# A change to a kernel

A Trainium2 kernel in raw Bass. Each change is traced through the code before it is run; then its result is given, and at the end why.

## The inputs

The reference program's inputs, by name, type and shape:

~~~text
x: float32 [2, 256, 128]
ctx_1024: float32 [2, 512, 128]
mask_1x1xSxS2_ik0: int32 [1, 1, 256, 512]
L0_attn_in_proj_weight: float32 [384, 128]
L0_attn_in_proj_bias: float32 [384]
L0_attn_rel_pos_keys: float32 [33, 128]
L0_attn_out_w: float32 [128, 128]
L0_attn_out_b: float32 [128]
L0_xattn_wq: float32 [128, 128]
L0_xattn_bq: float32 [128]
L0_xattn_wk: float32 [128, 128]
L0_xattn_bk: float32 [128]
L0_xattn_wv: float32 [128, 128]
L0_xattn_bv: float32 [128]
L0_xattn_wo: float32 [128, 128]
L0_xattn_bo: float32 [128]
L0_ffn_gate_w: float32 [128, 8]
L0_ffn_gate_b: float32 [8]
L0_ffn_w1: float32 [8, 128, 512]
L0_ffn_b1: float32 [8, 512]
L0_ffn_w2: float32 [8, 512, 128]
L0_ffn_b2: float32 [8, 128]
L0_ffn_ws1: float32 [128, 512]
L0_ffn_bs1: float32 [512]
L0_ffn_ws2: float32 [512, 128]
L0_ffn_bs2: float32 [128]
~~~

## The kernel

This version passes the check below. Parts that the changes do not touch are left out, as marked.

~~~python
from contextlib import ExitStack
import concourse.bass as bass
from concourse import mybir
F32 = mybir.dt.float32
F32R = mybir.dt.float32r
BF16 = mybir.dt.bfloat16
I32 = mybir.dt.int32
U32 = mybir.dt.uint32
ALU = mybir.AluOpType
ACT = mybir.ActivationFunctionType
AX = mybir.AxisListType
P = 128
B = 2
S = 256
SK = 512
H = 16
D = P // H
NT = B * S // P
QT = S // P
KT = SK // P
E = 8
EX = E + 1
HID = 512
HC = HID // P
GH = 4
NG = H // GH
QROWS = 32
KROWS = 2 + 3 * D
VROWS = 16
STEPS = B * NG
LN_EPS = 1e-5
HEAD_SCALE = float(D) ** -0.5
NEG = -1e9
LOWEST = -3.0e38
WARM = 24
KEEP = (8, 2, 3, 4, 2, 6, 3, 2, 6)
KEYS_FIRST = 3
SPLIT_FROM = 4
LAG = 4
AHEAD = 6
IN_STEPS = 15
REL = 16
PROJ_W = 4 * P
ROW = {}
_at = 0
for _name, _n in (("in_b", 3 * P), ("rel", 3 * D), ("out_b", P), ("bq", P), ("bv", P), ("bo", P),
                  ("gate_b", E), ("iota", E), ("e", 4), ("minus_half", 4)):
    ROW[_name] = (_at, _at + _n)
    _at += _n
ROW_N = _at
COL = {}
_at = 0
for _name, _n in (("ident", P), ("out_w", P), ("wq", P), ("wo", P), ("gate_w", E), ("b1", EX * HC), ("bk", 1)):
    COL[_name] = (_at, _at + _n)
    _at += _n
COL_N = _at
def decoder_layer(nc, x_t_w, x_tok, ctx_w, cols, rows, b2_rows, mask, w1, w2, heads, weights, out):
    with ExitStack() as ctx:
        def sb(name, shape, dt=F32):
            return ctx.enter_context(nc.sbuf_tensor(name, shape, dt))
        def sem(name):
            return ctx.enter_context(nc.semaphore(name))
        def views(region, *shapes):
            out, at = [], 0
            for shape in shapes:
                n = 1
                for k in shape:
                    n *= k
                v = region[:, at:at + n]
                names = "abcd"[:len(shape)]
                if len(shape) > 1:
                    v = v.rearrange(f"p ({' '.join(names)}) -> p {' '.join(names)}", **dict(zip(names, shape)))
                out.append(v)
                at += n
            assert at <= region.shape[1]
            return out
        region_p = sb("region_p", [P, 2 * GH * KT * S])
        region_m = sb("region_m", [P, QT * SK + B * PROJ_W])
        region_n = sb("region_n", [P, QT * SK])
        region_x = sb("region_x", [P, B * S + PROJ_W])
        region_j = sb("region_j", [P, 4 * SK // 2])
        region_b = sb("region_b", [P, NT * P])
        region_t = sb("region_t", [P, NT * P])
        [xw] = views(region_x, (B * S + PROJ_W,))
        kf, kh_, kl_, cw, qkkv, prod, xtok = views(
            region_p, (B * SK,), (B * SK,), (B * SK,), (B * SK + 2 * P,),
            (NT, PROJ_W), (B, B, QT * P),
            (NT, P))
        kh, kl = kh_.bitcast(F32R), kl_.bitcast(F32R)
        col = sb("col", [P, COL_N])
        row = sb("row", [P, ROW_N])
        b2r = sb("b2r", [EX, P])
        msk, bias_qkkv = views(region_m, (QT, SK), (B, PROJ_W))
        msk = msk.bitcast(I32)
        w1s = sb("w1s", [P, EX, HID])
        w2s = sb("w2s", [P, EX, HC, P])
        def rw(name):
            return row[:, ROW[name][0]:ROW[name][1]]
        def cl(name):
            return col[:, COL[name][0]:COL[name][1]]
        ident = cl("ident")
        sc = sb("sc", [P, B, B, QT * H])
        smax = sb("smax", [P, B, QT * H])
        sd = sb("sd", [P, B, B, QT * H])
        se = sb("se", [P, B, B, QT * H])
        ssum = sb("ssum", [P, B, QT * H])
        srec = sb("srec", [P, B, QT * H])
        sp_ = sb("sp_", [P, B, B, QT * H])
        [ones] = views(region_j, (B * SK,))
        att, att_t = views(region_x, (NT, P), (NT * P,))
        [xb] = views(region_b, (NT, P))
        res = sb("res", [P, NT, P])
        stats = sb("stats", [P, NT, 6])
        mv = sb("mv", [P, NT, 2])
        vare = sb("vare", [P, NT])
        rstd = sb("rstd", [P, NT])
        x1 = sb("x1", [P, NT, P])
        [x1b] = views(region_b, (NT, P))
        [x1_t] = views(region_t, (NT * P,))
        [gone] = views(region_n, (QT, SK))
        none_ = sb("none_", [P, QT])
        any_ = sb("any_", [P, QT])
        qsc = sb("qsc", [P, QT])
        big = sb("big", [P, QT])
        bqs = sb("bqs", [P, QT, P])
        mbias = sb("mbias", [P, QT, SK])
        mbias_t = sb("mbias_t", [P, KT, S], BF16)
        ident_b = sb("ident_b", [P, P], BF16)
        kx = sb("kx", [P, NG, GH, B * SK], F32R)
        vx = sb("vx", [P, B * KT, H, VROWS])
        qf = sb("qf", [P, NT, P])
        qx = sb("qx", [P, NT, H, QROWS])
        qx_t = sb("qx_t", [P, NG, NT * P], F32R)
        qm_t = sb("qm_t", [P, 2, S], F32R)
        junk = region_j[:, :].bitcast(BF16).rearrange("p (n k) -> p n k", n=4)
        rowmax = sb("rowmax", [P, NT, H])
        [pt] = views(region_p, (2 * GH, KT * S))
        orec = sb("orec", [P, QT, GH])
        att2, ot = views(region_x, (NT, P), (2, S))
        [att2_t, comb_t] = views(region_t, (S,), (S,))
        x2, x2_t = views(region_n, (NT, P), (B, S))
        logit = sb("logit", [P, NT, E])
        top = sb("top", [P, NT, 8])
        topi = sb("topi", [P, NT, 8], U32)
        topf = sb("topf", [P, NT, 2])
        gap = sb("gap", [P, NT])
        e2 = sb("e2", [P, NT])
        den = sb("den", [P, NT])
        gw = sb("gw", [P, NT, 2])
        hot = sb("hot", [P, NT, E])
        comb = sb("comb", [P, NT, EX])
        hs_first, acc, fin = views(region_m, (4, S), (B, S), (NT, P))
        spare = sb("spare", [P, HID], F32R)
        qx_flat = qx_t[:, :, :].rearrange("p a n -> p (a n)")
        x2h, x2l = [qx_flat[:, B * S * k:B * S * (k + 1)].rearrange("p (b n) -> p b n", b=B) for k in range(2)]
        [tmp] = views(region_j, (S,))
        h_high, h_low = [qx[:, 2 * k:2 * k + 2, :, :].bitcast(F32R).rearrange("p t h r -> p (t h r)")
                         .rearrange("p (u n) -> p u n", u=4) for k in range(2)]
        chunk = [kx[:, a, g, 0:HID] for a in range(NG) for g in range(GH)]
        chunk += [kx[:, a, g, SK:SK + HID] for a in range(NG - 1) for g in range(GH)]
        chunk += [qx_flat[:, (2 + k) * HID:(3 + k) * HID] for k in range(2)]
        chunk += [kx[:, NG - 1, g, SK:SK + HID] for g in range(GH)]
        chunk += [qm_t[:, :, :].rearrange("p k n -> p (k n)"), spare[:, :]]
        order = [E] + list(range(E))
        w_high, w_low = chunk[0::2], chunk[1::2]
        cb = pt[:, 0:4, :].rearrange("p s n -> p (s n)").rearrange("p (b e n) -> p b e n", b=B, e=E)
        hs_second = pt[:, 4, :].rearrange("p (u n) -> p u n", u=4)
        def hs(u):
            return (hs_first if u % 8 < 4 else hs_second)[:, u % 4, :]
        bank = [ctx.enter_context(nc.psum_tensor(f"bank{i}", [P, 512], F32)) for i in range(8)]
        turn = bank[7]
        in_bias, in_x_rest = sem("in_bias"), sem("in_x_rest")
        in_row, in_xw, in_cw, in_col = sem("in_row"), sem("in_xw"), sem("in_cw"), sem("in_col")
        in_x, in_mask, in_w1, in_w2, in_b2 = sem("in_x"), sem("in_mask"), sem("in_w1"), sem("in_w2"), sem("in_b2")
        ones_ready, in_ones, heads_done, kx_rows, out_done = sem("ones_ready"), sem("in_ones"), sem("heads_done"), sem("kx_rows"), sem("out_done")
        qkv_ready, qkv_taken = sem("qkv_ready"), sem("qkv_taken")
        sd_ready, se_ready = sem("sd_ready"), sem("se_ready")
        gone_ready, qx_pad = sem("gone_ready"), sem("qx_pad")
        wh_ready, wl_ready, x2t_ready, x2l_ready = (
            sem("wh_ready"), sem("wl_ready"), sem("x2t_ready"), sem("x2l_ready"))
        comb_stored = sem("comb_stored")
        cb_ready = [sem(f"cb_ready{j}") for j in range(E // 2)]
        high_by_v, high_by_a, low_by_v, low_by_g = sem("high_by_v"), sem("high_by_a"), sem("low_by_v"), sem("low_by_g")
        mul_done = sem("mul_done")
        att_ready = sem("att_ready")
        var_ready, rstd_ready = sem("var_ready"), sem("rstd_ready")
        x1_ready, xb_ready, x1b_ready = sem("x1_ready"), sem("xb_ready"), sem("x1b_ready")
        kt_ready, kt_taken = sem("kt_ready"), sem("kt_taken")
        v_ready, v_taken = sem("v_ready"), sem("v_taken")
        kx_zero_v, kx_zero_g, kx_zero_a, vx_pad = sem("kx_zero_v"), sem("kx_zero_g"), sem("kx_zero_a"), sem("vx_pad")
        kl_ready, identb_ready = sem("kl_ready"), sem("identb_ready")
        mbias_ready, mt_ready, mt_taken = sem("mbias_ready"), sem("mt_ready"), sem("mt_taken")
        qx_ready, qxt_ready, qxt_taken = sem("qx_ready"), sem("qxt_ready"), sem("qxt_taken")
        turn_full, turn_free = sem("turn_full"), sem("turn_free")
        s_ready, max_done, negmax_ready = sem("s_ready"), sem("max_done"), sem("negmax_ready")
        st_ready, exp_done = sem("st_ready"), sem("exp_done")
        pv_ready, pv_taken, pv_zero = sem("pv_ready"), sem("pv_taken"), sem("pv_zero")
        x2_ready, comb_ready = sem("x2_ready"), sem("comb_ready")
        gap_ready, e2_ready = sem("gap_ready"), sem("e2_ready")
        up_ready, gelu_done, down_done, acc_done = sem("up_ready"), sem("gelu_done"), sem("down_done"), sem("acc_done")
        fin_ready = sem("fin_ready")
        warm_ready = sem("warm_ready")
        v_chain, g_chain = sem("v_chain"), sem("g_chain")
        inside = {(0, 0): "att_t1", (0, 1): "out_w1", (1, 1): "x1_t1", (1, 2): "q1", (2, 0): "qt2", (2, 1): "qt3",
                  (6, 0): "att2_t0", (6, 1): "wo0", (7, 0): "x2_t0", (7, 1): "gate0", (7, 3): "o6"}
        for i in range(2, STEPS):
            inside[i, 2] = f"o{i - 2}"
        turns = ["att_t0", "out_w0", "x1_t0", "q0", "qm0"]
        for i in range(STEPS):
            turns += [inside[i, g] for g in range(GH) if (i, g) in inside]
            if i + 1 < STEPS:
                turns.append(f"qm{i + 1}")
        later = {1: "o7", 5: "att2_t1", 9: "wo1", 12: "b20", 16: "x2_t1", 20: "gate1", 27: "comb_t1",
                 41: "fin0", 48: "b21"}
        turns += ["comb_t0"] + [later[u] for u in sorted(later)] + ["fin1"]
        taken = {u + AHEAD - 1: what for u, what in later.items()}
        at = {what: u for u, what in taken.items()}
        turn_no = {what: k for k, what in enumerate(turns)}
        def full(what):
            return turn_no[what] + 1
        UNITS = B * EX * HC
        block = ctx.enter_context(nc.Block())
        def q_parts(b):
            parts = qx[:, 2 * b:2 * b + 2, :, 2:2 + 3 * D].rearrange("p t h (d j) -> p t h d j", j=3)
            return [qf[:, 2 * b:2 * b + 2, :].rearrange("p t (h d) -> p t h d", h=H)] + \
                [parts[:, :, :, :, j].bitcast(F32R) for j in range(3)]
        def score_bank(n):
            return bank[(0, 1, 4, 5)[n % 4]] if n < 2 * GH else bank[n % 2]
        @block.sync
        def _(sp):
            sp.dma_start(xw[:, 0:PROJ_W + P], x_t_w[:, 0:PROJ_W + P]).then_inc(in_xw, 16)
            sp.dma_start(xw[:, PROJ_W + P:], x_t_w[:, PROJ_W + P:]).then_inc(in_x_rest, 16)
            sp.dma_start(row[:, 0:ROW["out_b"][0]], rows[:, 0:ROW["out_b"][0]]).then_inc(in_bias, 16)
            sp.dma_start(cw[:, :], ctx_w).then_inc(in_cw, 16)
            sp.dma_start(row[:, ROW["out_b"][0]:], rows[:, ROW["out_b"][0]:]).then_inc(in_row, 16)
            sp.dma_start(col[:, :], cols).then_inc(in_col, 16)
            sp.dma_start(xtok[:, :, :], x_tok).then_inc(in_x, 16)
            sp.dma_start(msk[:, :, :], mask).then_inc(in_mask, 16)
            sp.wait_ge(ones_ready, 1)
            sp.wait_ge(kx_zero_v, 1)
            sp.wait_ge(kx_zero_a, 3)
            sp.wait_ge(kx_zero_g, 1)
            for g in range(GH):
                sp.dma_start(kx[32 * g:32 * g + 2, :, g, :].bitcast(F32),
                             ones[0:2, :].unsqueeze(1).broadcast_to([2, NG, B * SK])).then_inc(in_ones, 16)
            parts = heads.rearrange("h d j n -> (h d) j n")
            sp.wait_ge(kt_taken, 4)
            for j in (0, 2):
                sp.dma_start(parts[:, j, :], kh_[:, :]).then_inc(heads_done, 16)
            sp.wait_ge(kl_ready, 1)
            sp.dma_start(parts[:, 1, :], kl_[:, :]).then_inc(heads_done, 16)
            sp.wait_ge(heads_done, 16 * 3)
            for g in range(GH):
                sp.dma_start(kx[32 * g + 2:32 * g + KROWS, :, g, :].bitcast(F32),
                             heads.rearrange("(a g) d j n -> g (d j) a n", g=GH)[g]).then_inc(kx_rows, 16)
            sp.dma_start(w1s[:, :, :], w1).then_inc(in_w1, 16)
            sp.dma_start(b2r[:, :], b2_rows).then_inc(in_b2, 16)
            sp.dma_start(w2s[:, :, :, :], w2).then_inc(in_w2, 16)
            for b in range(B):
                sp.wait_ge(turn_free, full(f"comb_t{b}"))
                sp.dma_start(weights[b], comb_t[0:E, 0:S]).then_inc(comb_stored, 16)
                sp.wait_ge(comb_stored, 16 * (b + 1))
                sp.wait_ge(pv_ready, STEPS - 1)
                for e in range(0, E, 2):
                    if b:
                        sp.wait_ge(mul_done, e + 2)
                    sp.dma_start(cb[:, b, e:e + 2, :].rearrange("p e n -> p (e n)"),
                                 weights[b, e:e + 2, :].rearrange("e n -> (e n)").unsqueeze(0)
                                 .broadcast_to([P, 2 * S])).then_inc(cb_ready[e // 2], 16)
            for b in range(B):
                sp.wait_ge(fin_ready, b + 1)
                sp.dma_start(out[b].rearrange("(t p) d -> p t d", p=P), fin[:, 2 * b:2 * b + 2, :])\
                    .then_inc(out_done, 16)
            sp.wait_ge(out_done, 16 * B)
        @block.gpsimd
        def _(pool):
            pool.memset(ones[0:2, :], 1.0).then_inc(ones_ready, 1)
            pool.memset(kx[:, 2:4, :, :].bitcast(F32), 0.0).then_inc(kx_zero_g, 1)
            pool.wait_ge(in_row, 16)
            pool.wait_ge(in_x, 16)
            pool.tensor_tensor(xb[:, :, :], xtok[:, :, :], rw("out_b").unsqueeze(1).broadcast_to([P, NT, P]),
                               ALU.add).then_inc(xb_ready, 1)
            pool.wait_ge(in_mask, 16)
            pool.tensor_scalar(gone[:, :, :], msk[:, :, :], 0.0, None, ALU.is_equal).then_inc(gone_ready, 1)
            pool.wait_ge(kt_taken, 4)
            pool.tensor_tensor(kl[:, :], kf[:, :], kh[:, :].bitcast(F32), ALU.subtract).then_inc(kl_ready, 1)
            pool.memset(qx[:, :, :, 0:2], 0.0).then_inc(qx_pad, 1)
            pool.memset(qx[:, :, :, 2 + 3 * D:QROWS], 0.0).then_inc(qx_pad, 1)
            pool.memset(vx[:, :, :, D:D + 1], 1.0).then_inc(vx_pad, 1)
            pool.memset(vx[:, :, :, D + 1:VROWS], 0.0).then_inc(vx_pad, 1)
            pool.memset(comb[:, :, E:EX], 1.0).then_inc(vx_pad, 1)
            def inv_sqrt(k, t0):
                pool.wait_ge(var_ready, k)
                pool.tensor_tensor(rstd[:, t0:t0 + 2], vare[:, t0:t0 + 2], rw("minus_half")[:, 0:2], ALU.pow)\
                    .then_inc(rstd_ready, 1)
            def router_exp(b):
                pool.wait_ge(gap_ready, b + 1)
                pool.tensor_tensor(e2[:, 2 * b:2 * b + 2], rw("e")[:, 0:2], gap[:, 2 * b:2 * b + 2], ALU.pow)\
                    .then_inc(e2_ready, 1)
            def weights_low(m):
                pool.wait_ge(wh_ready, m + 1)
                src = w1s[:, order[m // 2], :] if m % 2 == 0 else \
                    w2s[:, order[m // 2], :, :].rearrange("p c n -> p (c n)")
                pool.tensor_tensor(w_low[m], src, w_high[m].bitcast(F32), ALU.subtract).then_inc(wl_ready, 1)
# ... lines 305 to 309 left out
            q_heads, high, high2, low = q_parts(1)
            pool.wait_ge(turn_free, full("q1"))
            pool.tensor_copy(high, q_heads).then_inc(g_chain, 1)
            pool.tensor_copy(high2, q_heads).then_inc(g_chain, 1)
            pool.wait_ge(g_chain, 2)
            pool.tensor_tensor(low, q_heads, high.bitcast(F32), ALU.subtract).then_inc(qx_ready, 1)
            for m in range(IN_STEPS):
                weights_low(m)
                if m == 10:
                    inv_sqrt(3, 0)
                if m == 13:
                    router_exp(0)
            for u in range(UNITS):
                if u % 2 == 0:
                    pool.wait_ge(high_by_v, u // 2 + 1)
                    if u >= 4:
                        pool.wait_ge(down_done, u - 3)
                    pool.tensor_tensor(h_low[:, u % 4, :], hs(u), h_high[:, u % 4, :].bitcast(F32),
                                       ALU.subtract).then_inc(low_by_g, 1)
                if u == at["wo1"] + 1:
                    inv_sqrt(4, 2)
                if u in (13, 17, 21):
                    weights_low(15 + (u - 13) // 4)
                if u == at["gate1"]:
                    router_exp(1)
                if u == at["fin0"] + 1:
                    inv_sqrt(5, 0)
            inv_sqrt(6, 2)
        @block.scalar
        def _(act):
            act.wait_ge(kx_zero_v, 1)
            act.activation(kx[:, 1, 0:2, :], kx[:, 0, 0:2, :].bitcast(F32), ACT.Copy).then_inc(kx_zero_a, 1)
            act.activation(kx[:, 1, 2:4, :], kx[:, 0, 0:2, :].bitcast(F32), ACT.Copy).then_inc(kx_zero_a, 1)
            act.activation(kx[:, 0, 2:4, :], kx[:, 0, 0:2, :].bitcast(F32), ACT.Copy).then_inc(kx_zero_a, 1)
            act.wait_ge(in_col, 16)
            for b in range(B):
                act.wait_ge(kt_ready, b + 1)
                act.activation(kf[:, b * SK:(b + 1) * SK], bank[4 + b][:, :], ACT.Identity, bias=cl("bk"))\
                    .then_inc(kt_taken, 1)
                act.activation(kh[:, b * SK:(b + 1) * SK], bank[4 + b][:, :], ACT.Identity, bias=cl("bk"))\
                    .then_inc(kt_taken, 1)
            def self_exp(t):
                act.wait_ge(sd_ready, t + 1)
                act.activation(se[:, t, :, :], sd[:, t, :, :], ACT.Exp, scale=HEAD_SCALE).then_inc(se_ready, 1)
            def take(what, dst, src):
                act.wait_ge(turn_full, full(what))
                act.activation(dst, src, ACT.Copy).then_inc(turn_free, 1)
            def weights_high(m):
                src = w1s[:, order[m // 2], :] if m % 2 == 0 else \
                    w2s[:, order[m // 2], :, :].rearrange("p c n -> p (c n)")
                act.activation(w_high[m], src, ACT.Copy).then_inc(wh_ready, 1)
            def take_x2(b):
                act.wait_ge(turn_full, full(f"x2_t{b}"))
                act.activation(x2_t[:, b, :], turn[:, 0:S], ACT.Copy).then_inc(x2t_ready, 1)
                act.activation(x2h[:, b, :], turn[:, 0:S], ACT.Copy).then_inc(turn_free, 1)
            def unit_high(u):
                act.wait_ge(gelu_done, u + 1)
                if u >= 4:
                    act.wait_ge(down_done, u - 3)
                act.activation(h_high[:, u % 4, :], hs(u), ACT.Copy).then_inc(high_by_a, 1)
            def take_values(i):
                if i >= 2:
                    act.wait_ge(turn_full, full(f"o{i - 2}"))
                act.wait_ge(pv_ready, i + 1)
                act.activation(ot[:, i % 2, :], bank[6][:, 0:S], ACT.Copy).then_inc(pv_taken, 1)
            self_exp(0)
            take("att_t0", att_t[:, 0:S], turn[:, 0:S])
            for half in range(2):
                act.wait_ge(mt_ready, half + 1)
                act.activation(mbias_t[:, 2 * half:2 * half + 2, :].rearrange("p k q -> p (k q)"),
                               bank[1 + 2 * half][:, :], ACT.Copy).then_inc(mt_taken, 1)
            take("x1_t0", x1_t[:, 0:S], turn[:, 0:S])
            self_exp(1)
            for pair in range(2):
                act.wait_ge(qxt_ready, pair + 1)
                act.activation(qx_t[:, 2 * pair:2 * pair + 2, 0:S],
                               bank[2 + pair][:, :].rearrange("p (a q) -> p a q", a=2), ACT.Copy)\
                    .then_inc(qxt_taken, 1)
            for i in range(STEPS):
                for g in range(GH):
                    n = GH * i + g
                    act.wait_ge(st_ready, n + 1)
                    if i >= 2:
                        act.wait_ge(pv_ready, i - 1)
                    pair = 2 + 2 * (n % 2)
                    for j in range(2):
                        act.activation(pt[:, n % (2 * GH), 512 * j:512 * j + 512], bank[pair + j][:, :], ACT.Exp)\
                            .then_inc(exp_done, 1)
                    if g == 0 and i >= 2:
                        take_values(i - 2)
                    what = inside.get((i, g))
                    if what == "att_t1":
                        take(what, att_t[:, S:2 * S], turn[:, 0:S])
                    if what == "x1_t1":
                        take(what, x1_t[:, S:2 * S], turn[:, 0:S])
                    if what in ("qt2", "qt3"):
                        pair = int(what[2]) - 2
                        take(what, qx_t[:, 2 * pair:2 * pair + 2, S:2 * S],
                             turn[:, :].rearrange("p (a q) -> p a q", a=2))
                    if what == "att2_t0":
                        take(what, att2_t[:, :], turn[:, 0:S])
                    if what == "x2_t0":
                        take_x2(0)
                    m = GH * (i - SPLIT_FROM) + g
                    if m == 0:
                        act.wait_ge(in_w1, 16)
                        act.wait_ge(in_w2, 16)
                    if 0 <= m < IN_STEPS:
                        weights_high(m)
                    if (i, g) == (STEPS - 1, 2):
                        take_values(STEPS - 2)
            for u in range(UNITS):
                e, hc = order[u // HC % EX], u % HC
                act.wait_ge(up_ready, u + 1)
                if u >= 8:
                    act.wait_ge(low_by_v if u % 2 else low_by_g, (u - 8) // 2 + 1)
                act.activation(hs(u), bank[u % 4][:, 0:S], ACT.Gelu,
                               bias=col[:, COL["b1"][0] + e * HC + hc:COL["b1"][0] + e * HC + hc + 1])\
                    .then_inc(gelu_done, 1)
                if u % 2 == 0 and u:
                    unit_high(u - 1)
                if u == 1:
                    take_values(STEPS - 1)
                    take("comb_t0", comb_t[0:EX, :], turn[0:EX, 0:S])
                what = taken.get(u)
                if what == "att2_t1":
                    take(what, att2_t[:, :], turn[:, 0:S])
                if what == "x2_t1":
                    take_x2(1)
                if what == "comb_t1":
                    act.wait_ge(comb_stored, 16)
                    take(what, comb_t[0:EX, :], turn[0:EX, 0:S])
                if u in (11, 15, 19):
                    weights_high(15 + (u - 11) // 4)
            unit_high(UNITS - 1)
        @block.tensor
        def _(pe):
            def turn_begin(what):
                if turn_no[what]:
                    pe.wait_ge(turn_free, turn_no[what])
            pe.wait_ge(warm_ready, 1)
            for k in range(WARM):
                pe.matmul(turn[:, 0:P], ident_b[:, :], ident_b[:, :], start=True, stop=True)
            def keep_clock(n, into):
                for k in range(n):
                    pe.matmul(into[:, 0:P], ident, ident, start=True, stop=True)
            pe.wait_ge(in_xw, 16)
            for t in range(NT):
                if t == 1:
                    pe.wait_ge(in_x_rest, 16)
                pe.matmul(bank[t][:, :], xw[:, PROJ_W + t * P:PROJ_W + (t + 1) * P], xw[:, 0:PROJ_W],
                          start=True, stop=True).then_inc(qkv_ready, 1)
            pe.wait_ge(in_cw, 16)
            for b in range(B):
                pe.matmul(bank[4 + b][:, :], cw[:, B * SK:B * SK + P], cw[:, b * SK:(b + 1) * SK],
                          start=True, stop=True).then_inc(kt_ready, 1)
            for b in range(B):
                if b == 1:
                    pe.wait_ge(qkv_taken, 1)
                for k in range(KT):
                    mm = pe.matmul(bank[6 * (1 - b)][:, k * P:(k + 1) * P],
                                   cw[:, (b * KT + k) * P:(b * KT + k + 1) * P],
                                   cw[:, B * SK + P:B * SK + 2 * P], start=True, stop=True)
                mm.then_inc(v_ready, 1)
            def masks_t():
                pe.wait_ge(mbias_ready, QT)
                pe.wait_ge(qkv_taken, NT)
                for half in range(2):
                    for k in range(2):
                        for q in range(QT):
                            kt = 2 * half + k
                            mm = pe.transpose(bank[1 + 2 * half][:, (k * QT + q) * P:(k * QT + q + 1) * P],
                                              mbias[:, q, kt * P:(kt + 1) * P], ident)
                    mm.then_inc(mt_ready, 1)
            def turn_tiles(what, src, b):
                turn_begin(what)
                for q in range(QT):
                    mm = pe.transpose(turn[:, q * P:(q + 1) * P], src[:, 2 * b + q, :], ident)
                mm.then_inc(turn_full, 1)
            def turn_product(what, lhs, rhs, n):
                turn_begin(what)
                for q in range(QT):
                    mm = pe.matmul(turn[:, q * P:q * P + n], lhs[:, q * P:(q + 1) * P], rhs, start=True, stop=True)
                mm.then_inc(turn_full, 1)
            def parts_t(dst, b, pair, done):
                for a2 in range(2):
                    for q in range(QT):
                        a = 2 * pair + a2
                        mm = pe.transpose(dst[:, (a2 * QT + q) * P:(a2 * QT + q + 1) * P],
                                          qx[:, 2 * b + q, GH * a:GH * a + GH, :], ident)
                mm.then_inc(done, 1)
# ... lines 501 to 532 left out
            pe.wait_ge(in_col, 16)
            keep_clock(KEEP[0], turn)
            issue("att_t0")
            pe.wait_ge(kt_taken, 4)
            keep_clock(KEEP[1], bank[5])
            issue("out_w0")
            keep_clock(KEEP[2], bank[5])
            masks_t()
            keep_clock(KEEP[3], bank[5])
            issue("x1_t0")
            keep_clock(KEEP[4], bank[5])
            issue("q0")
            keep_clock(KEEP[5], bank[5])
            pe.wait_ge(mt_taken, 2)
            pe.wait_ge(qx_pad, 2)
# ... lines 548 to 550 left out
            def scores(i, g):
                b, a = i // NG, i % NG
                for q in range(QT):
                    n = 2 * (GH * i + g) + q
                    behind = 4 if n < 2 * GH else 2
                    if n >= behind:
                        pe.wait_ge(max_done, n - behind + 1)
                    pe.matmul(score_bank(n)[:, :], qx_t[:, a, (2 * b + q) * P:(2 * b + q + 1) * P],
                              kx[:, a, g, b * SK:(b + 1) * SK], start=True, stop=True).then_inc(s_ready, 1)
            def turn_negmax(i):
                b, a = i // NG, i % NG
                pe.wait_ge(negmax_ready, i + 1)
                turn_begin(f"qm{i}")
                for q in range(QT):
                    mm = pe.transpose(turn[:, q * P:(q + 1) * P], qx[:, 2 * b + q, GH * a:GH * a + GH, :], ident)
                mm.then_inc(turn_full, 1)
# ... lines 567 to 598 left out
            def turn_out(i):
                pe.wait_ge(pv_taken, i + 1)
                turn_begin(f"o{i}")
                for q in range(QT):
                    mm = pe.transpose(turn[:, q * P:(q + 1) * P], ot[:, i % 2, q * P:(q + 1) * P], ident)
                mm.then_inc(turn_full, 1)
            keep_clock(KEEP[6], bank[5])
            pe.wait_ge(v_taken, 1)
            pe.wait_ge(qxt_taken, 2)
            pe.wait_ge(in_ones, 16 * GH)
            pe.wait_ge(kx_rows, 16 * GH)
            for g in range(GH):
                scores(0, g)
                keep_clock(KEEP[7], turn)
            keep_clock(KEEP[8], turn)
            pe.wait_ge(identb_ready, 1)
            turn_negmax(0)
            for i in range(STEPS):
                for g in range(GH):
                    if i + 1 < STEPS:
                        if i + 1 == NG and g == 0:
                            pe.wait_ge(turn_free, full("qt2"))
                        if i + 1 == NG + 2 and g == 0:
                            pe.wait_ge(turn_free, full("qt3"))
                        scores(i + 1, g)
                    if g == 0 and i >= 2:
                        values(i - 2, KEYS_FIRST, KT)
                    scores_t(i, g)
                    if (i, g) in inside:
                        issue(inside[i, g])
                    if (i, g) == (STEPS - 1, 2):
                        values(i - 1, 0, KT)
                if 1 <= i < STEPS - 1:
                    values(i - 1, 0, KEYS_FIRST)
                if i + 1 < STEPS:
                    turn_negmax(i + 1)
            def up(u):
# ... lines 636 to 647 left out
            def down(u):
# ... lines 649 to 654 left out
                if n == 2 and hc == 0:
                    pe.wait_ge(pv_taken, STEPS)
                pe.wait_ge(high_by_a if u % 2 else high_by_v, u // 2 + 1)
                w = slice(hc * P, (hc + 1) * P)
# ... lines 659 to 664 left out
            def turn_comb(b):
                pe.wait_ge(comb_ready, b + 1)
                turn_begin(f"comb_t{b}")
                for q in range(QT):
                    mm = pe.transpose(turn[0:EX, q * P:(q + 1) * P], comb[:, 2 * b + q, :], ident)
                mm.then_inc(turn_full, 1)
            def turn_b2(b):
                pe.wait_ge(turn_free, full(f"comb_t{b}"))
                turn_begin(f"b2{b}")
                pe.matmul(turn[:, 0:S], b2r[:, :], comb_t[0:EX, :], start=True, stop=True).then_inc(turn_full, 1)
            def turn_fin(b):
                pe.wait_ge(acc_done, EX * (b + 1))
                turn_begin(f"fin{b}")
                for q in range(QT):
                    mm = pe.transpose(turn[:, q * P:(q + 1) * P], acc[:, b, q * P:(q + 1) * P], ident)
                mm.then_inc(turn_full, 1)
            pe.wait_ge(max_done, 2 * GH * STEPS)
            pe.wait_ge(in_b2, 16)
            for u in range(3):
                up(u)
            values(STEPS - 1, 0, KT)
            turn_comb(0)
            for u in range(3, AHEAD):
                up(u)
            for u in range(UNITS):
                down(u)
                what = later.get(u, "")
                if what.startswith("comb_t"):
                    turn_comb(1)
# ... lines 694 to 697 left out
                elif what:
                    issue(what)
                if u + AHEAD < UNITS:
                    up(u + AHEAD)
            turn_fin(1)
        @block.vector
        def _(dve):
            chain = [0]
            def link(ins):
                chain[0] += 1
                ins.then_inc(v_chain, 1)
                dve.wait_ge(v_chain, chain[0])
            def note(ins):
                chain[0] += 1
                ins.then_inc(v_chain, 1)
                return chain[0]
# ... lines 714 to 729 left out
            def sum_qkkv(t):
                dve.wait_ge(qkv_ready, t + 1)
                dve.tensor_tensor(qkkv[:, t, :], bank[t][:, :], bias_qkkv[:, t // QT, :], ALU.add)\
                    .then_inc(qkv_taken, 1)
# ... lines 734 to 749 left out
            def self_probs(t):
                dve.wait_ge(se_ready, t + 1)
                link(dve.tensor_tensor(ssum[:, t, :], se[:, t, 0, :], se[:, t, 1, :], ALU.add))
                link(dve.reciprocal(srec[:, t, :], ssum[:, t, :]))
                dve.tensor_tensor(sp_[:, t, :, :], se[:, t, :, :],
                                  srec[:, t, :].unsqueeze(1).broadcast_to([P, B, QT * H]), ALU.mult)\
                    .then_inc(v_chain, 1)
                chain[0] += 1
            def self_values(t):
                dve.wait_ge(v_chain, chain[0])
                for s in range(B):
                    dve.tensor_tensor(prod[:, t, s, :].rearrange("p (q h d) -> p q h d", q=QT, h=H),
                                      qkkv[:, 2 * s:2 * s + 2, 3 * P:4 * P].rearrange("p q (h d) -> p q h d", h=H),
                                      sp_[:, t, s, :].rearrange("p (q h) -> p q h", q=QT).unsqueeze(3)
                                      .broadcast_to([P, QT, H, D]), ALU.mult).then_inc(v_chain, 1)
                chain[0] += 2
                dve.wait_ge(v_chain, chain[0])
                dve.tensor_tensor(att[:, 2 * t:2 * t + 2, :].rearrange("p q n -> p (q n)"),
                                  prod[:, t, 0, :], prod[:, t, 1, :], ALU.add).then_inc(att_ready, 1)
# ... lines 769 to 781 left out
            def context_values(b):
                dve.wait_ge(v_ready, b + 1)
                dve.tensor_tensor(vx[:, b * KT:(b + 1) * KT, :, 0:D],
                                  bank[6 * (1 - b)][:, :].rearrange("p (k h d) -> p k h d", k=KT, h=H),
                                  rw("bv").rearrange("p (h d) -> p h d", h=H).unsqueeze(1)
                                  .broadcast_to([P, KT, H, D]), ALU.add).then_inc(v_taken, 1)
            def norm(k, b, dst, done, src=None):
                for q in range(QT):
                    dve.bn_stats(stats[:, 2 * b + q, :], src[:, q, :] if src is not None else res[:, 2 * b + q, :]).then_inc(v_chain, 1)
                chain[0] += 2
                dve.wait_ge(v_chain, chain[0])
                for q in range(QT):
                    dve.bn_aggr(mv[:, 2 * b + q, :], stats[:, 2 * b + q, :]).then_inc(v_chain, 1)
                chain[0] += 2
                dve.wait_ge(v_chain, chain[0])
                dve.tensor_scalar(vare[:, 2 * b:2 * b + 2], mv[:, 2 * b:2 * b + 2, 1], LN_EPS, None, ALU.add)\
                    .then_inc(var_ready, 1)
            def norm_end(k, b, dst, done, src=None):
                dve.wait_ge(rstd_ready, k)
                for q in range(QT):
                    t = 2 * b + q
                    ins = dve.tensor_scalar(dst[:, t, :], src[:, q, :] if src is not None else res[:, t, :], mv[:, t, 0:1], rstd[:, t:t + 1],
                                            ALU.subtract, ALU.mult)
                    if q == 0:
                        ins.then_inc(v_chain, 1)
                        chain[0] += 1
                ins.then_inc(done, 1)
            def residual(b):
                dve.wait_ge(turn_full, full(f"out_w{b}"))
                dve.wait_ge(xb_ready, 1)
                dve.tensor_tensor(res[:, 2 * b:2 * b + 2, :], turn[:, 0:S].rearrange("p (q n) -> p q n", q=QT),
                                  xb[:, 2 * b:2 * b + 2, :], ALU.add).then_inc(turn_free, 1)
# ... lines 814 to 849 left out
            def row_max(i, g):
                b, a = i // NG, i % NG
                for q in range(QT):
                    n = 2 * (GH * i + g) + q
                    dve.wait_ge(s_ready, n + 1)
                    if n >= 4:
                        dve.wait_ge(max_done, n - 3)
                    h = GH * a + g
                    dve.tensor_tensor_reduce(junk[:, n % 4, :], score_bank(n)[:, :], mbias[:, q, :], 1.0, LOWEST,
                                             ALU.add, ALU.max, rowmax[:, 2 * b + q, h:h + 1]).then_inc(max_done, 1)
            def neg_max(i):
                b, a = i // NG, i % NG
                dve.wait_ge(max_done, 2 * GH * (i + 1))
                if i == 0:
                    dve.wait_ge(qxt_ready, 2)
                if i == NG:
                    dve.wait_ge(turn_full, full("qt3"))
                m = rowmax[:, 2 * b:2 * b + 2, GH * a:GH * a + GH]
                high = qx[:, 2 * b:2 * b + 2, GH * a:GH * a + GH, 0:1]
                low = qx[:, 2 * b:2 * b + 2, GH * a:GH * a + GH, 1:2]
                link(dve.tensor_scalar(high.bitcast(F32R), m.unsqueeze(3), -1.0, None, ALU.mult))
                for q in range(QT):
                    ins = dve.scalar_tensor_tensor(low[:, q].bitcast(F32R), m[:, q].unsqueeze(2), -1.0, high[:, q],
                                                   ALU.mult, ALU.subtract)
                    if q == 0:
                        ins.then_inc(v_chain, 1)
                        chain[0] += 1
                ins.then_inc(negmax_ready, 1)
            def take_negmax(i):
                dve.wait_ge(turn_full, full(f"qm{i}"))
                if i >= 2:
                    dve.wait_ge(st_ready, GH * (i - 1))
                dve.tensor_copy(qm_t[:, i % 2, :], turn[:, 0:S]).then_inc(turn_free, 1)
            def take_out(i):
                b, a = i // NG, i % NG
                dve.wait_ge(turn_full, full(f"o{i}"))
                o = turn[:, 0:S].rearrange("p (q g r) -> p q g r", q=QT, g=GH)
                link(dve.reciprocal(orec[:, :, :].unsqueeze(3), o[:, :, :, D:D + 1]))
                dst = att2[:, 2 * b:2 * b + 2, a * GH * D:(a + 1) * GH * D].rearrange("p q (g d) -> p q g d", g=GH)
                dve.tensor_tensor(dst, o[:, :, :, 0:D], orec[:, :, :].unsqueeze(3).broadcast_to([P, QT, GH, D]),
                                  ALU.mult).then_inc(turn_free, 1)
            def after_attention(b):
                dve.wait_ge(turn_full, full(f"wo{b}"))
                dve.wait_ge(x1b_ready, 1)
                dve.tensor_tensor(res[:, 2 * b:2 * b + 2, :], turn[:, 0:S].rearrange("p (q n) -> p q n", q=QT),
                                  x1b[:, 2 * b:2 * b + 2, :], ALU.add).then_inc(turn_free, 1)
                dve.wait_ge(turn_free, full(f"wo{b}"))
                norm(3 + b, b, x2, x2_ready)
            def x2_low(b):
                dve.wait_ge(x2t_ready, b + 1)
                dve.wait_ge(turn_free, full(f"x2_t{b}"))
                dve.tensor_tensor(x2l[:, b, :], x2_t[:, b, :], x2h[:, b, :].bitcast(F32), ALU.subtract)\
                    .then_inc(x2l_ready, 1)
            def both(step, b):
                for t in range(2 * b, 2 * b + 2):
                    step(t).then_inc(v_chain, 1)
                chain[0] += 2
                dve.wait_ge(v_chain, chain[0])
            def router(b):
                two = slice(2 * b, 2 * b + 2)
                dve.wait_ge(turn_full, full(f"gate{b}"))
                dve.tensor_tensor(logit[:, two, :], turn[:, 0:S].rearrange("p (q n) -> p q n", q=QT)[:, :, 0:E],
                                  rw("gate_b").unsqueeze(1).broadcast_to([P, QT, E]), ALU.add).then_inc(turn_free, 1)
                dve.wait_ge(turn_free, full(f"gate{b}"))
                both(lambda t: dve.max(top[:, t, :], logit[:, t, :]), b)
                both(lambda t: dve.max_index(topi[:, t, :], top[:, t, :], logit[:, t, :]), b)
                dve.tensor_copy(topf[:, two, :], topi[:, two, 0:2]).then_inc(v_chain, 1)
                chain[0] += 1
                dve.tensor_tensor(gap[:, two], top[:, two, 1], top[:, two, 0], ALU.subtract).then_inc(gap_ready, 1)
            def router_end(b):
                two = slice(2 * b, 2 * b + 2)
                dve.wait_ge(e2_ready, b + 1)
                link(dve.tensor_scalar(den[:, two], e2[:, two], 1.0, None, ALU.add))
                link(dve.reciprocal(gw[:, two, 0], den[:, two]))
                link(dve.tensor_tensor(gw[:, two, 1], e2[:, two], gw[:, two, 0], ALU.mult))
            def router_weights(b):
                two = slice(2 * b, 2 * b + 2)
                for t in range(2 * b, 2 * b + 2):
                    dve.tensor_scalar(hot[:, t, :], rw("iota"), topf[:, t, 0:1], gw[:, t, 0:1],
                                      ALU.is_equal, ALU.mult).then_inc(v_chain, 1)
                    chain[0] += 1
                both(lambda t: dve.tensor_scalar(comb[:, t, 0:E], rw("iota"), topf[:, t, 1:2], gw[:, t, 1:2],
                                                 ALU.is_equal, ALU.mult), b)
                ins = dve.tensor_tensor(comb[:, two, 0:E], comb[:, two, 0:E], hot[:, two, :], ALU.add)
                ins.then_inc(comb_ready, 1)
                dve.wait_ge(comb_ready, b + 1)
            def acc_bias(b):
                dve.wait_ge(turn_full, full(f"b2{b}"))
                dve.wait_ge(acc_done, acc_no[0])
                dve.tensor_tensor(acc[:, b, :], turn[:, 0:S], acc[:, b, :], ALU.add).then_inc(turn_free, 1)
                dve.wait_ge(turn_free, full(f"b2{b}"))
                dve.engine_nop().then_inc(acc_done, 1)
                acc_no[0] += 1
            acc_no = [0]
            def accumulate(n):
                b, o = n // EX, n % EX
                dve.wait_ge(down_done, HC * (n + 1))
                src = bank[4 + n % 3][:, 0:S]
                if o == 0:
                    dve.tensor_tensor(acc[:, b, :], src, x2_t[:, b, :], ALU.add).then_inc(mul_done, 1)
                else:
                    if o % 2:
                        dve.wait_ge(cb_ready[o // 2], 16 * (b + 1))
                    if acc_no[0]:
                        dve.wait_ge(acc_done, acc_no[0])
                    dve.tensor_tensor(tmp[:, :], src, cb[:, b, order[o], :], ALU.mult).then_inc(mul_done, 1)
            def accumulate_end(n):
                b, o = n // EX, n % EX
                dve.wait_ge(mul_done, n + 1)
                if o == 0:
                    return
                dve.wait_ge(acc_done, acc_no[0])
                dve.tensor_tensor(acc[:, b, :], tmp[:, :], acc[:, b, :], ALU.add).then_inc(acc_done, 1)
                acc_no[0] += 1
            def unit_parts(u):
                if u >= 4:
                    dve.wait_ge(down_done, u - 3)
                if u % 2 == 0:
                    dve.wait_ge(gelu_done, u + 1)
                    dve.tensor_copy(h_high[:, u % 4, :], hs(u)).then_inc(high_by_v, 1)
                else:
                    dve.wait_ge(high_by_a, u // 2 + 1)
                    dve.tensor_tensor(h_low[:, u % 4, :], hs(u), h_high[:, u % 4, :].bitcast(F32),
                                      ALU.subtract).then_inc(low_by_v, 1)
            def last_norm(b):
                dve.wait_ge(turn_full, full(f"fin{b}"))
                norm(5 + b, b, fin, fin_ready, turn[:, 0:S].rearrange("p (q n) -> p q n", q=QT))
            def last_norm_end(b):
                norm_end(5 + b, b, fin, fin_ready, turn[:, 0:S].rearrange("p (q n) -> p q n", q=QT))
                dve.wait_ge(fin_ready, b + 1)
                dve.engine_nop().then_inc(turn_free, 1)
            dve.wait_ge(mbias_ready, QT)
            for g in range(GH):
                row_max(0, g)
            neg_max(0)
            take_negmax(0)
            for i in range(STEPS):
                for g in range(GH):
                    if i + 1 < STEPS:
                        row_max(i + 1, g)
                    what = inside.get((i, g - 1), "")
                    if (i, g) == (1, 0):
                        dve.wait_ge(v_taken, 2)
                        dve.memset(bank[6][:, 0:S], 0.0).then_inc(pv_zero, 1)
                    if what == "out_w1":
                        residual(1)
                        dve.wait_ge(turn_free, full("out_w1"))
                        norm(2, 1, x1, x1_ready)
                    if (i, g) == (1, 0):
                        norm_end(2, 1, x1, x1_ready)
                    if what == "q1":
                        split_q(1)
                    if what.startswith("o") and what[1:].isdigit():
                        take_out(int(what[1:]))
                    if what == "wo0":
                        after_attention(0)
                    if (i, g) == (7, 0):
                        norm_end(3, 0, x2, x2_ready)
                    if what == "gate0":
                        x2_low(0)
                        router(0)
                if i + 1 < STEPS:
                    neg_max(i + 1)
                    take_negmax(i + 1)
            take_out(6)
            router_end(0)
            router_weights(0)
            for u in range(UNITS):
                unit_parts(u)
                what = taken.get(u)
                if what == "o7":
                    take_out(7)
                if what == "wo1":
                    after_attention(1)
                if u == at["wo1"] + 3:
                    norm_end(4, 1, x2, x2_ready)
                if what in ("b20", "b21"):
                    acc_bias(int(what[-1]))
                if what == "gate1":
                    x2_low(1)
                    router(1)
                if u == at["gate1"] + 2:
                    router_end(1)
                if u == at["gate1"] + 3:
                    router_weights(1)
                if what == "fin0":
                    last_norm(0)
                if u == at["fin0"] + 2:
                    last_norm_end(0)
                if u % HC == LAG % HC and u >= HC + LAG:
                    accumulate((u - HC - LAG) // HC)
                if u % HC == (LAG + 1) % HC and u >= HC + LAG + 1:
                    accumulate_end((u - HC - LAG - 1) // HC)
            done = (UNITS - HC - LAG - 1) // HC
            for n in range(done + (0 if (UNITS - 1) % HC == LAG % HC else 1), B * EX):
                accumulate(n)
                accumulate_end(n)
            last_norm(1)
            last_norm_end(1)
_OUT = ((B, S, P), "float32")
def kernel(**inputs):
    import numpy as np
    import concourse.bacc as bacc
    from concourse.bass_utils import run_bass_kernel_spmd
    def a(name):
        return np.asarray(inputs[name])
    x, c = a("x"), a("ctx_1024")
    w = a("L0_attn_in_proj_weight").T
    arrays = {
        "x_t_w": np.concatenate([w[:, 0:2 * P], w[:, P:3 * P], x.reshape(B * S, P).T], axis=1),
        "x_tok": x.reshape(NT, P, P).transpose(1, 0, 2),
        "ctx_w": np.concatenate([c.reshape(B * SK, P).T, a("L0_xattn_wk").T, a("L0_xattn_wv").T], axis=1),
        "cols": np.concatenate([
            np.eye(P, dtype=np.float32), a("L0_attn_out_w").T, a("L0_xattn_wq").T, a("L0_xattn_wo").T,
            a("L0_ffn_gate_w"), a("L0_ffn_b1").reshape(E * HC, P).T, a("L0_ffn_bs1").reshape(HC, P).T,
            a("L0_xattn_bk").reshape(P, 1)], axis=1),
        "rows": np.concatenate([
            a("L0_attn_in_proj_bias"), a("L0_attn_rel_pos_keys")[REL - 1:REL + 2, 0:D].reshape(-1),
            a("L0_attn_out_b"), a("L0_xattn_bq"), a("L0_xattn_bv"), a("L0_xattn_bo"), a("L0_ffn_gate_b"),
            np.arange(E, dtype=np.float32), np.full(4, np.e, np.float32), np.full(4, -0.5, np.float32)])[None, :],
        "b2_rows": np.concatenate([a("L0_ffn_b2"), a("L0_ffn_bs2")[None, :]], axis=0),
        "mask": a("mask_1x1xSxS2_ik0").reshape(QT, P, SK).transpose(1, 0, 2),
        "w1": np.concatenate([a("L0_ffn_w1"), a("L0_ffn_ws1")[None]], axis=0).transpose(1, 0, 2),
        "w2": np.concatenate([a("L0_ffn_w2"), a("L0_ffn_ws2")[None]], axis=0)
              .reshape(EX, HC, P, P).transpose(2, 0, 1, 3),
    }
    arrays = {k: np.ascontiguousarray(v) for k, v in arrays.items()}
    nc = bacc.Bacc("TRN2", target_bir_lowering=False, num_devices=1)
    aps = {k: nc.dram_tensor(k, v.shape, mybir.dt.from_np(v.dtype), kind="ExternalInput").ap()
           for k, v in arrays.items()}
    aps["rows"] = aps["rows"].broadcast_to([P, ROW_N])
    y = nc.dram_tensor("y", _OUT[0], F32, kind="ExternalOutput").ap()
    heads = nc.dram_tensor("heads", (H, D, 3, B * SK), F32, kind="Internal").ap()
    weights = nc.dram_tensor("weights", (B, E, S), F32, kind="Internal").ap()
    decoder_layer(nc, *aps.values(), heads, weights, y)
    r = run_bass_kernel_spmd(nc, [arrays], core_ids=[0])
    return r.results[0]["y"]
~~~

## The check

Each version is built for the chip and then run in the instruction-level simulator with its race detector on. The run must end, and the outputs must be finite and agree with the reference within bounds. A version can fail by a data race, a semaphore race, a deadlock, NaN or inf, wrong values, a read of memory that it has not written, or a refusal by the build. The simulator fills memory that was never written with NaN and refuses most reads of bytes that still belong to an earlier tile.

## Change 1, to the kernel above

~~~diff
--- before.py
+++ after.py
@@ -201,7 +201,7 @@
         fin_ready = sem("fin_ready")
         warm_ready = sem("warm_ready")
         v_chain, g_chain = sem("v_chain"), sem("g_chain")
-        inside = {(0, 0): "att_t1", (0, 1): "out_w1", (1, 1): "x1_t1", (1, 2): "q1", (2, 0): "qt2", (2, 1): "qt3",
+        inside = {(0, 0): "att_t1", (0, 1): "out_w1", (1, 1): "x1_t1", (1, 3): "q1", (2, 0): "qt2", (2, 1): "qt3",
                   (6, 0): "att2_t0", (6, 1): "wo0", (7, 0): "x2_t0", (7, 1): "gate0", (7, 3): "o6"}
         for i in range(2, STEPS):
             inside[i, 2] = f"o{i - 2}"
~~~

### Trace

1. The diff has one hunk. In `inside`, the key of `"q1"` goes from `(1, 2)` to `(1, 3)`. It touches no buffer shape. It touches the users of `inside`: the `turns` list, PE's `issue`, ACT's `inside.get((i, g))`, DVE's `inside.get((i, g - 1), "")`, and through them bank 7 (`turn`), `turn_full`, `turn_free`, `qf`, `qx`, `qx_ready`.

2. Does the order of turns shift? `turns` starts att_t0 0, out_w0 1, x1_t0 2, q0 3, qm0 4. Step i=0 adds att_t1 5, out_w1 6, qm1 7. Step i=1 walks g from 0 to 3: x1_t1 at g=1 is 8, q1 at g=3 is 9, then qm2 is 10. The loop `for i in range(2, STEPS): inside[i, 2] = ...` starts at 2, so it does not overwrite row 1. The numbers equal those before; `full("q1")` is 10 and `full("qm2")` is 11. That closes.

3. PE side: `if (i, g) in inside: issue(inside[i, g])` now issues q1 after `scores_t(1, 3)` instead of after `scores_t(1, 2)`. It is still between x1_t1 and `turn_negmax(2)`, so PE's turn order agrees with `turns`. The body of `issue` is left out; no claim is made about its extra waits.

4. ACT side: at `(1, 3)`, `what` becomes "q1". The listed branches are att_t1, x1_t1, qt2/qt3, att2_t0 and x2_t0. None matches, so ACT neither reads the turn nor increments `turn_free` for q1. This was also so at `(1, 2)`; the consumer has to be DVE.

5. DVE side: does the lagged lookup still meet q1? `what = inside.get((i, g - 1), "")` runs with g in `range(GH)`, that is 0..3, so g-1 is -1, 0, 1, 2. For i=1:
   - g=0 looks up (1,-1): empty; `bank[6]` memset and `norm_end(2, 1, x1, x1_ready)` run.
   - g=1 looks up (1,0): empty.
   - g=2 looks up (1,1): x1_t1, no branch.
   - g=3 looks up (1,2): now empty.

   At i=2, g=0 looks up (2,-1), not (1,3). The key (1,3) is never looked up, so `if what == "q1": split_q(1)` never fires.

6. Could another line stand in for it? The table already has one entry at g=3, `(7, 3): "o6"`, and that one is served after the loop by the explicit `take_out(6)`. No such explicit call exists for q1 in the printed DVE loop or after it. The body of `split_q` is only partly visible as a name; but the pool's `pool.wait_ge(turn_free, full("q1"))` shows that q1's turn release is expected from another engine, and ACT gives none (step 4). A call in the lines left out ahead of `row_max(0, g)` could not be the consumer, because q1 depends on x1_t1, which follows `norm(2, 1, ...)` inside this loop.

7. Counts from there. The turns 0..8 are released: att_t0, x1_t0, att_t1 and x1_t1 by ACT, the rest by DVE, so `turn_free` reaches 9. PE issues q1 once `turn_free` is 9, and `turn_full` becomes 10. Nobody increments `turn_free` to 10.
   - PE at the end of i=1: `turn_negmax(2)` first waits `negmax_ready` 3, which DVE's `neg_max(2)` gives; then `turn_begin("qm2")` waits `turn_free` >= 10. It stays at 9.
   - DVE: `take_negmax(2)` waits `turn_full` >= 11; PE has given 10.
   - Pool: blocked at `turn_free` >= 10, before `tensor_copy(high, q_heads)`.
   - ACT: at i=2 it waits `st_ready` for n=8, which PE would only give in the i=2 trip.

   PE waits for a release that only DVE code could make, and DVE waits for PE's next turn. Nothing can break this.

8. Does something else fail sooner? Up to that point the change only delays one PE turn and removes one DVE consumer. Bank 7 is not overwritten without a release, as `turn_begin` still guards it. `qf` and `qx` for b=1 are not read early: the pool is held before its copies, and the later qt2 and qt3 turns lie beyond the blocked `turn_negmax(2)`. No new race, stale read or bad operand appears in the printed lines.

9. Weighing: the lost `split_q(1)` leaves `turn_free` at 9 on every schedule, so the hang at qm2 is certain, and nothing found precedes it. The forecast is a deadlock of PE, DVE, pool and ACT around turn 10, with sync stuck behind them waiting for comb_t0.

Verdict before the run: it deadlocks (chance of passing: 2 in 100).

### Result

The version deadlocked.

~~~text
DeadlockException: Deadlock detected!
simulate(): machine quiescent with 25 timeline(s) still parked — deadlock:
  core 0 I-1093: parked on SemWait { wait: SyncWait { sync_type: semaphore, id: 159, ant_name: Some("turn_free"), wait_mode: sem_ge_imm, wait_value: Some(10), wait_reg: None }, receive_overhead_ns: 29 }
  core 0 I-129: parked on SemWait { wait: SyncWait { sync_type: semaphore, id: 159, ant_name: Some("turn_free"), wait_mode: sem_ge_imm, wait_value: Some(10), wait_reg: None }, receive_overhead_ns: 35 }
[cut]
~~~

## Trying a fix

Steps 5 and 7 found it: the two printed waits for `turn_free` at 10 (I-1093, I-129) need the release of `q1`; the rest is cut. A repair can call `split_q(1)` after `g` = 3 of `i` = 1, before `take_negmax(2)`; only `"o6"` shares that column, and it is served.

~~~diff
--- before.py
+++ after.py
@@ -1010,4 +1010,6 @@
                         router(0)
                 if i + 1 < STEPS:
+                    if inside.get((i, GH - 1)) == "q1":
+                        split_q(1)
                     neg_max(i + 1)
                     take_negmax(i + 1)
~~~

After `row_max(2, 3)` the Vector engine takes turn 10 and raises `turn_free` to 10 before it waits for `qm2`. The Tensor engine issues `q1` without needing `neg_max(2)`, so no circle closes. The risk lies in the left-out bodies of `split_q` and `issue`: the query split for `b` = 1 now ends later, nearer to `qt2`, whose likely wait on `qx_ready` must cover it. That wait was needed before too, so a pass is expected. Chance of passing: 92 in 100.

The patched version passed the check.

The pass confirms that calling `split_q(1)` after the loop over `g` cures the fault while `q1` stays at `(1, 3)`; nothing was run on a chip. "takes turn 10" is off by one: `q1` is number 9 in `turns`. The forecast's wait on `qx_ready` is a guess at left-out lines. The old `q1` branch now stays unused, and any other new key at g=3 would still miss the loop's lookup.

## Why change 1 failed

The deciding rule comes from the code: every turn placed in `inside` needs a consumer that releases `turn`, reached through a lookup of its key or, as for `"o6"`, through an explicit call. Before the change, `(1, 2)` was met by the lagged lookup at i=1, g=3, which protected these lines. A chip would be harmed too: the Trainium skill's page on debugging hangs lists unsatisfiable semaphore waits as a cause of hangs (not run).

The trace in hindsight. The forecast was right, and steps 5 and 7 decided it; both hold when recounted. The releases of out_w0 and q0 in step 7 rest on left-out calls, and what `split_q` does was inferred. The deadlock settles that no left-out line released `q1` in that run, and the pass of the patched version bears out that `split_q(1)` gives the missing release.

To carry over. When an entry moves in a schedule table that several engines read, run each engine's own lookup over its index range, offsets such as `g - 1` included, and confirm that the consumer which releases the shared bank still meets the new key or is called explicitly in time.
